# Attention scores: the max-subtraction matmuls of two key tiles grouped into four 32-row matmuls per group

A Trainium2 kernel in raw Bass, reviewed for correctness before it was run.

## The reference

~~~python
import numpy as np
import jax
import jax.numpy as jnp
def _softmax(x, axis=-1):
    return jax.nn.softmax(x, axis=axis)
def _gelu(x):
    return jax.nn.gelu(x, approximate=True)
def _silu(x):
    return jax.nn.silu(x)
def _sigmoid(x):
    return jax.nn.sigmoid(x)
def _layernorm(x, axis=-1, eps=1e-5):
    m = jnp.mean(x, axis=axis, keepdims=True)
    v = jnp.var(x, axis=axis, keepdims=True)
    return (x - m) / jnp.sqrt(v + eps)
def _scatter_add(tgt, idx, src, axis=0):
    return tgt.at[idx].add(src)
def _segment_sum(src, seg, n):
    return jax.ops.segment_sum(src, seg, n)
kernel_name = 'mk_conv_seq_d2_conv_nchw256_01032a'
def setup_inputs(seed: int = 0):
    np.random.seed(seed)
    _w = jnp.asarray
    def _rec_inputs():
        import jax
        import jax.numpy as jnp
        _gk = jax.random.key(seed)
        x = -0.0005207 + 1.001 * jax.random.normal(jax.random.fold_in(_gk, 1), (2, 256, 64, 64), jnp.float32)
        return x
    x = _rec_inputs()
    def _L0_conv_setup():
        import jax, jax.numpy as jnp
        import numpy as np
        GROUPS = 32
        NUM_HEADS = 4
        EPS = 1e-05
        def group_norm(x, weight, bias):
            b, c, h, w = x.shape
            xg = x.reshape(b, GROUPS, c // GROUPS, h, w)
            mu = xg.mean(axis=(2, 3, 4), keepdims=True)
            var = xg.var(axis=(2, 3, 4), keepdims=True)
            xn = ((xg - mu) * jax.lax.rsqrt(var + EPS)).reshape(b, c, h, w)
            return xn * weight[None, :, None, None] + bias[None, :, None, None]
        key = jax.random.key(seed)
        ks = jax.random.split(key, 5)
        B, C, H, W = (2, 256, 64, 64)
        x = jax.random.normal(ks[0], (B, C, H, W), dtype=jnp.float32)
        gn_weight = jnp.ones((C,), dtype=jnp.float32)
        gn_bias = jnp.zeros((C,), dtype=jnp.float32)
        qkv_weight = jax.random.normal(ks[1], (3 * C, C), dtype=jnp.float32) / np.sqrt(C)
        qkv_bias = jax.random.normal(ks[2], (3 * C,), dtype=jnp.float32) * 0.02
        proj_weight = jax.random.normal(ks[3], (C, C), dtype=jnp.float32) / np.sqrt(C)
        proj_bias = jax.random.normal(ks[4], (C,), dtype=jnp.float32) * 0.02
        return {'x': x, 'gn_weight': gn_weight, 'gn_bias': gn_bias, 'qkv_weight': qkv_weight, 'qkv_bias': qkv_bias, 'proj_weight': proj_weight, 'proj_bias': proj_bias}
    _L0_conv_all = _L0_conv_setup()
    _L0_conv_in = {k: v for k, v in _L0_conv_all.items() if k in ('gn_weight', 'gn_bias', 'qkv_weight', 'qkv_bias', 'proj_weight', 'proj_bias', )}
    del _L0_conv_all
    def _L1_conv_setup():
        import jax, jax.numpy as jnp
        import numpy as np
        EPS = 1e-05
        def batch_norm(x, gamma, beta):
            mean = jnp.mean(x, axis=(0, 2, 3), keepdims=True)
            var = jnp.mean((x - mean) ** 2, axis=(0, 2, 3), keepdims=True)
            xhat = (x - mean) * jax.lax.rsqrt(var + EPS)
            return xhat * gamma[None, :, None, None] + beta[None, :, None, None]
        def quantize_w1bit(w):
            E = jax.lax.stop_gradient(jnp.mean(jnp.abs(w)))
            wq = E * jnp.sign(w)
            return w + jax.lax.stop_gradient(wq - w)
        def conv3x3(x, w):
            return jax.lax.conv_general_dilated(x, w, window_strides=(1, 1), padding=((1, 1), (1, 1)), dimension_numbers=('NCHW', 'OIHW', 'NCHW'))
        key = jax.random.key(seed)
        ks = jax.random.split(key, 3)
        B, Cin, Cout, H, W = (32, 256, 256, 56, 56)
        return {'x': jax.random.normal(ks[0], (B, Cin, H, W), jnp.float32), 'gamma0': jnp.ones((Cin,), jnp.float32), 'beta0': jnp.zeros((Cin,), jnp.float32), 'w0': jax.random.normal(ks[1], (Cout, Cin, 3, 3), jnp.float32) * 0.05, 'gamma1': jnp.ones((Cout,), jnp.float32), 'beta1': jnp.zeros((Cout,), jnp.float32), 'w1': jax.random.normal(ks[2], (Cout, Cout, 3, 3), jnp.float32) * 0.05}
    _L1_conv_all = _L1_conv_setup()
    _L1_conv_in = {k: v for k, v in _L1_conv_all.items() if k in ('gamma0', 'beta0', 'w0', 'gamma1', 'beta1', 'w1', )}
    del _L1_conv_all
    return {
        "x": x,
        "L0_conv_gn_weight": _L0_conv_in["gn_weight"],
        "L0_conv_gn_bias": _L0_conv_in["gn_bias"],
        "L0_conv_qkv_weight": _L0_conv_in["qkv_weight"],
        "L0_conv_qkv_bias": _L0_conv_in["qkv_bias"],
        "L0_conv_proj_weight": _L0_conv_in["proj_weight"],
        "L0_conv_proj_bias": _L0_conv_in["proj_bias"],
        "L1_conv_gamma0": _L1_conv_in["gamma0"],
        "L1_conv_beta0": _L1_conv_in["beta0"],
        "L1_conv_w0": _L1_conv_in["w0"],
        "L1_conv_gamma1": _L1_conv_in["gamma1"],
        "L1_conv_beta1": _L1_conv_in["beta1"],
        "L1_conv_w1": _L1_conv_in["w1"],
    }
def reference(x, L0_conv_gn_weight, L0_conv_gn_bias, L0_conv_qkv_weight, L0_conv_qkv_bias, L0_conv_proj_weight, L0_conv_proj_bias, L1_conv_gamma0, L1_conv_beta0, L1_conv_w0, L1_conv_gamma1, L1_conv_beta1, L1_conv_w1):
    import jax
    import jax.numpy as jnp
    def _L0_conv_ref(x, gn_weight, gn_bias, qkv_weight, qkv_bias, proj_weight, proj_bias):
        import jax, jax.numpy as jnp
        import numpy as np
        GROUPS = 32
        NUM_HEADS = 4
        EPS = 1e-05
        def group_norm(x, weight, bias):
            b, c, h, w = x.shape
            xg = x.reshape(b, GROUPS, c // GROUPS, h, w)
            mu = xg.mean(axis=(2, 3, 4), keepdims=True)
            var = xg.var(axis=(2, 3, 4), keepdims=True)
            xn = ((xg - mu) * jax.lax.rsqrt(var + EPS)).reshape(b, c, h, w)
            return xn * weight[None, :, None, None] + bias[None, :, None, None]
        b, c, h, w = x.shape
        nh = NUM_HEADS
        hd = c // nh
        x_in = x
        xn = group_norm(x, gn_weight, gn_bias)
        qkv = jnp.einsum('oc,bchw->bohw', qkv_weight, xn) + qkv_bias[None, :, None, None]
        q, k, v = jnp.split(qkv, 3, axis=1)
        q = q.reshape(b, nh, hd, h * w)
        k = k.reshape(b, nh, hd, h * w)
        v = v.reshape(b, nh, hd, h * w)
        attn = jnp.einsum('bhdk,bhdq->bhkq', q, k) / np.sqrt(hd).astype(np.float32)
        attn = jax.nn.softmax(attn, axis=-1)
        out = jnp.einsum('bhkq,bhdq->bhdk', attn, v).reshape(b, c, h, w)
        out = jnp.einsum('oc,bchw->bohw', proj_weight, out) + proj_bias[None, :, None, None]
        return x_in + out
    def _L1_conv_ref(x, gamma0, beta0, w0, gamma1, beta1, w1):
        import jax, jax.numpy as jnp
        import numpy as np
        EPS = 1e-05
        def batch_norm(x, gamma, beta):
            mean = jnp.mean(x, axis=(0, 2, 3), keepdims=True)
            var = jnp.mean((x - mean) ** 2, axis=(0, 2, 3), keepdims=True)
            xhat = (x - mean) * jax.lax.rsqrt(var + EPS)
            return xhat * gamma[None, :, None, None] + beta[None, :, None, None]
        def quantize_w1bit(w):
            E = jax.lax.stop_gradient(jnp.mean(jnp.abs(w)))
            wq = E * jnp.sign(w)
            return w + jax.lax.stop_gradient(wq - w)
        def conv3x3(x, w):
            return jax.lax.conv_general_dilated(x, w, window_strides=(1, 1), padding=((1, 1), (1, 1)), dimension_numbers=('NCHW', 'OIHW', 'NCHW'))
        out = jax.nn.relu(batch_norm(x, gamma0, beta0))
        shortcut = x
        out = conv3x3(out, quantize_w1bit(w0))
        out = jax.nn.relu(batch_norm(out, gamma1, beta1))
        out = conv3x3(out, quantize_w1bit(w1))
        return out + shortcut
    def _gn(v, G=32, eps=1e-5):
        B_, C_, H_, W_ = v.shape
        g = v.reshape(B_, G, C_ // G, H_, W_)
        m = jnp.mean(g, axis=(2, 3, 4), keepdims=True)
        s = jnp.var(g, axis=(2, 3, 4), keepdims=True)
        return ((g - m) / jnp.sqrt(s + eps)).reshape(v.shape)
    def _ln_c(v, eps=1e-6):
        m = jnp.mean(v, axis=1, keepdims=True)
        s = jnp.var(v, axis=1, keepdims=True)
        return (v - m) / jnp.sqrt(s + eps)
    def _ln_t(v, eps=1e-5):
        m = jnp.mean(v, axis=-1, keepdims=True)
        s = jnp.var(v, axis=-1, keepdims=True)
        return (v - m) / jnp.sqrt(s + eps)
    def _to_tokens(v):
        B_, C_, H_, W_ = v.shape
        return v.reshape(B_, C_, H_ * W_).transpose(0, 2, 1)
    def _from_tokens(t, like):
        B_, C_, H_, W_ = like.shape
        return t.transpose(0, 2, 1).reshape(B_, C_, H_, W_)
    x = _L0_conv_ref(x, L0_conv_gn_weight, L0_conv_gn_bias, L0_conv_qkv_weight, L0_conv_qkv_bias, L0_conv_proj_weight, L0_conv_proj_bias)
    x = _L1_conv_ref(x, L1_conv_gamma0, L1_conv_beta0, L1_conv_w0, L1_conv_gamma1, L1_conv_beta1, L1_conv_w1)
    return x
_drawn_inputs = setup_inputs
def setup_inputs(seed=0):
    import zlib
    import numpy as np
    out = dict(_drawn_inputs(seed))
    spreads = {'L0_conv_gn_weight': (1.0, 0.2),
     'L0_conv_gn_bias': (0.0, 0.1),
     'L1_conv_gamma0': (1.0, 0.2),
     'L1_conv_beta0': (0.0, 0.1),
     'L1_conv_gamma1': (1.0, 0.2),
     'L1_conv_beta1': (0.0, 0.1)}
    factors = {'L0_conv_qkv_bias': 4.161, 'L0_conv_proj_bias': 5.059}
    for name, (base, spread) in spreads.items():
        noise = np.random.default_rng([zlib.crc32(name.encode()), seed]).standard_normal(out[name].shape)
        drawn = base * np.exp(spread * noise) if base else spread * noise
        out[name] = jnp.asarray(drawn.astype(out[name].dtype))
    for name, factor in factors.items():
        out[name] = (out[name] * factor).astype(out[name].dtype)
    return out
~~~

## The kernel before

This version passed the check below.

Parts that the change does not touch are left out, as marked.

~~~python
from contextlib import ExitStack
import numpy as np
import concourse.bass as bass
from concourse import mybir
ALU = mybir.AluOpType
ACT = mybir.ActivationFunctionType
F32 = mybir.dt.float32
F16 = mybir.dt.float16
AX = mybir.AxisListType
RMAX = bass.bass_isa.ReduceOp.max
P = 128
B, C, H, W = 2, 256, 64, 64
CB = C // P
HEADS = 4
HD = C // HEADS
GROUPS = 32
N = H * W
TB = 512
NB = N // TB
KT = N // P
QT = TB // P
UNITS = QT * NB
PBUF = 6
TAPS = 9
PW = W + 2
CR = 2 * TB // W
CT = CR * W
BLOCKS = H // CR
EPS = 1e-5
GN_EPS = BN_EPS = EPS
SHIFT = 32768.0
RANGE = 4096.0
GN_MAX = float(np.sqrt(C // GROUPS * N))
BN_MAX = float(np.sqrt(B * N))
GW, GB, QKVB, PB, BN0, BN1 = 0, 2, 4, 10, 12, 16
NPAR = 20
IDENT, GAVG, MASK = 0, P, 2 * P
NCONST = 2 * P + TB
BLOCKS_A = 2 * B * NB
PER_BATCH = 2 * (NB - 2) + NB
GROUPS_A = KT // 2
MID_AT = (6, 11)
ROWS_AT = GROUPS_A - 1
# ... lines 44 to 50 left out
DVE_HALVES = [kt for kt in range(11, KT - 2) if kt not in (15, 20, 25)]
DIVIDE_AT = {(4, 0): 0, (4, 1): 1, (5, 0): 2, (5, 1): 3}
NP = len(DIVIDE_AT)
PS = TB // NP
SUMS_AT = 2
# ... lines 56 to 59 left out
def build(nc, x, qkv_t, proj_t, w0_t, w1_t, par_d, const_d, out):
    x1_d = nc.dram_tensor("x1_scratch", (B, CB, P, N), F32, kind="Internal").ap()
    with ExitStack() as top:
        def sem(name):
            return top.enter_context(nc.semaphore(name))
        def sb(stack, name, shape, dt=F32):
            return stack.enter_context(nc.sbuf_tensor(name, shape, dt))
        ps = top.enter_context(nc.psum_tensor("ps", [P, 8, TB], F32))
        ps_s = ps[:, 0:4, :].rearrange("p (s h) n -> p s h n", s=2)
        ps_max = ps[:, 4:6, :]
        ps_o = ps[:, 6, :]
# ... lines 71 to 95 left out
        g = Shared()
        g.ps, g.ps_s, g.ps_max, g.ps_o, g.ps_misc, g.par, g.const = ps, ps_s, ps_max, ps_o, ps_misc, par, const
        g.signs0, g.wf, g.wsum, g.y_tile = signs0, wf, wsum, y_tile
        g.y_out, g.w_staged, g.wf_in, g.sign_done, g.wsum_ready = y_out, w_staged, wf_in, sign_done, wsum_ready
# ... lines 100 to 102 left out
        with ExitStack() as first:
            g.own = [slice(0, HD), slice(HD, P)]
            g.shift = sb(first, "shift", [P, P], F16)
            g.m_rows = sb(first, "m_rows", [P, 2, TB], F16)
            g.wst = sb(first, "wst", [P, CB, 3, P])
            g.y32 = sb(first, "y32", [P, 2, 2, TB])
# ... lines 109 to 118 left out
    nc.scalar.activation(g.wf[:], g.wf[:], ACT.Abs,
                         accum_out=g.wsum[:, layer, bass.ds(c, 1)]).then_inc(g.wsum_ready, 1)
def prologue(nc, x, qkv_t, proj_t, w0_t, par_d, const_d, g):
    par, const, ones = g.par, g.const, g.ones
    with ExitStack() as ctx:
        def sem(name):
            return ctx.enter_context(nc.semaphore(name))
        def sb(name, shape, dt=F32):
            return ctx.enter_context(nc.sbuf_tensor(name, shape, dt))
        xf = sb("xf", [P, B * CB, N])
        wq = sb("wq", [P, 2, CB, 3, P])
        wq_abs = sb("wq_abs", [P, 2, CB, 3, P])
        gn_st = sb("gn_st", [P, B * CB, NB, 6])
        mv = sb("mv", [P, B * CB, 2])
        mvg = sb("mvg", [P, B * CB, 2])
        dev = sb("dev", [P, B * CB])
        var = sb("var", [P, B * CB])
        std = sb("std", [P, B * CB])
        tmp = sb("tmp", [P, B * CB])
        spare = sb("spare", [P, B * CB])
        apar = sb("apar", [P, NPAR])
        xnb = sb("xnb", [P, CB])
        cbound = sb("cbound", [P, 2, CB])
        qkb = sb("qkb", [P, 4])
        loc = sb("loc", [P, 4])
        rb = sb("rb", [P, 4])
        par_in, const_in, wq_in, proj_in = sem("par_in"), sem("const_in"), sem("wq_in"), sem("proj_in")
        xf_in = [sem(f"xf_in{i}") for i in range(B * CB)]
        small = sem("small")
        wq_abs_ready, std_ready = sem("wq_abs_ready"), sem("std_ready")
        xnb_ready, mv_ready, dev_ready, var_ready = sem("xnb_ready"), sem("mv_ready"), sem("dev_ready"), sem("var_ready")
        loc_ready, bound_ready = sem("loc_ready"), sem("bound_ready")
        pool_set = sem("pool_set")
        small_mm, gmean_mm, gdev_mm = sem("small_mm"), sem("gmean_mm"), sem("gdev_mm")
        block = ctx.enter_context(nc.Block())
        @block.sync
        def _(sp):
            for i in range(B * CB):
                sp.dma_start(xf[:, i, :], x[i // CB, i % CB]).then_inc(xf_in[i], 16)
            for s in range(2):
                sp.dma_start(g.xn[:, s], x[0, :, :, s * TB:(s + 1) * TB].rearrange("c p n -> p c n")).then_inc(
                    g.xn_in[s], 16)
            sp.dma_start(g.wst[:].rearrange("p c j o -> p (c j o)"), qkv_t[0]).then_inc(g.w_staged, 16)
            sp.dma_start(g.wf[:], w0_t[0]).then_inc(g.wf_in, 16)
        @block.scalar
        def _(act):
            act.dma_start(par[:], par_d).then_inc(par_in, 16)
            act.dma_start(wq[:].rearrange("p h c j o -> p h (c j o)"),
                          qkv_t.rearrange("h p n -> p h n")).then_inc(wq_in, 16)
            act.dma_start(g.proj_w[:], proj_t.rearrange("c p o -> p c o")).then_inc(proj_in, 16)
            act.dma_start(const[:], const_d).then_inc(const_in, 16)
            act.wait_ge(wq_in, 16)
            nc.scalar.activation(wq_abs[:], wq[:], ACT.Abs).then_inc(wq_abs_ready, 1)
            act.wait_ge(var_ready, 1)
            nc.scalar.activation(std[:], var[:], ACT.Sqrt).then_inc(std_ready, 1)
            act.wait_ge(std_ready, 1)
            nc.scalar.activation(spare[:], std[:], ACT.Exp, scale=-1.0)
        @block.gpsimd
        def _(pool):
            nc.gpsimd.memset(ones[:], 1.0).then_inc(pool_set, 1)
            pool.wait_ge(pool_set, 1)
            nc.gpsimd.memset(g.m_rows[:], 0.0).then_inc(pool_set, 1)
            nc.gpsimd.memset(g.shift[:], 0.0).then_inc(pool_set, 1)
            pool.wait_ge(pool_set, 3)
            for h in range(2):
                s0 = g.own[h].start
                nc.gpsimd.memset(g.shift[s0:s0 + QT, :], SHIFT).then_inc(pool_set, 1)
            pool.wait_ge(pool_set, 5)
            pool.wait_ge(loc_ready, 1)
            nc.gpsimd.partition_all_reduce(g.bound[:], loc[:], P, RMAX).then_inc(bound_ready, 1)
        @block.tensor
        def _(pe):
            mm = nc.tensor.matmul
            pe.wait_ge(wq_abs_ready, 1)
            pe.wait_ge(xnb_ready, 1)
            for j in range(2):
                for hp in range(2):
                    for c in range(CB):
                        mm(g.ps_misc[:, 2 * j + hp:2 * j + hp + 1], wq_abs[:, hp, c, j, :], xnb[:, c:c + 1],
                           start=(c == 0), stop=(c == CB - 1))
            pe.wait_ge(proj_in, 16)
            for m in range(CB):
                for c in range(CB):
                    last = mm(g.ps_misc[:, 4 + m:5 + m], g.proj_w[:, c, m * P:(m + 1) * P],
                              par[:, QKVB + 4 + c:QKVB + 5 + c], start=(c == 0), stop=(c == CB - 1))
            last.then_inc(small_mm, 1)
            pe.wait_ge(const_in, 16)
            pe.wait_ge(mv_ready, 1)
            mm(g.ps[:, 1, 0:2 * B * CB], const[:, GAVG:GAVG + P], mv[:].rearrange("p a b -> p (a b)"),
               start=True, stop=True).then_inc(gmean_mm, 1)
            pe.wait_ge(dev_ready, 1)
            mm(g.ps[:, 2, 0:B * CB], const[:, GAVG:GAVG + P], dev[:], start=True, stop=True).then_inc(gdev_mm, 1)
            pe.sem_inc(g.pv_done, 1)
            pe.sem_inc(g.proj_ready, 4)
        @block.vector
        def _(dve):
            steps = [0]
            def step(ins):
                steps[0] += 1
                ins.then_inc(small, 1)
                dve.wait_ge(small, steps[0])
            v = nc.vector
            dve.wait_ge(par_in, 16)
            step(v.scalar_tensor_tensor(out=apar[:], in0=par[:], scalar=-1.0, in1=par[:], op0=ALU.mult, op1=ALU.max))
            v.scalar_tensor_tensor(out=xnb[:], in0=apar[:, GW:GW + 2], scalar=GN_MAX, in1=apar[:, GB:GB + 2],
                                   op0=ALU.mult, op1=ALU.add).then_inc(xnb_ready, 1)
            bn = apar[:, BN0:BN0 + 8].rearrange("p (l k c) -> p l k c", l=2, k=2)
            step(v.scalar_tensor_tensor(out=cbound[:], in0=bn[:, :, 0, :], scalar=BN_MAX, in1=bn[:, :, 1, :],
                                        op0=ALU.mult, op1=ALU.add))
            def stats(i):
                dve.wait_ge(xf_in[i], 16)
                for n in range(NB):
                    last = v.bn_stats(gn_st[:, i, n, :], xf[:, i, n * TB:(n + 1) * TB])
                step(last)
                return v.bn_aggr(mv[:, i, :], gn_st[:, i].rearrange("p n s -> p (n s)"))
            for i in range(B * CB):
                last = stats(i)
            last.then_inc(mv_ready, 1)
            dve.wait_ge(small_mm, 1)
            step(v.tensor_tensor(qkb[:], g.ps_misc[:, 0:4], apar[:, QKVB:QKVB + 4], ALU.add))
            step(v.tensor_tensor(g.proj_bias[:], g.ps_misc[:, 4:6], par[:, PB:PB + 2], ALU.add))
            step(v.tensor_reduce(loc[:, 0:2], qkb[:].rearrange("p (j h) -> p j h", j=2), AX.X, ALU.max))
            v.tensor_reduce(loc[:, 2:4], cbound[:], AX.X, ALU.max).then_inc(loc_ready, 1)
            dve.wait_ge(gmean_mm, 1)
            step(v.tensor_copy(mvg[:].rearrange("p a b -> p (a b)"), g.ps[:, 1, 0:2 * B * CB]))
            step(v.tensor_tensor(tmp[:], mv[:, :, 0], mvg[:, :, 0], ALU.subtract))
            v.tensor_tensor(dev[:], tmp[:], tmp[:], ALU.mult).then_inc(dev_ready, 1)
            dve.wait_ge(bound_ready, 1)
            step(v.tensor_scalar(g.bound[:], g.bound[:], 1e-6, None, ALU.max))
            step(v.reciprocal(rb[:], g.bound[:]))
            step(v.tensor_scalar(g.fscale[:], rb[:], RANGE, None, ALU.mult))
            step(v.tensor_scalar(g.exp_scale[:], g.bound[:, 0:1], g.bound[:, 1:2], 1.0 / (RANGE * RANGE * HD ** 0.5),
# ... lines 251 to 258 left out
            for b in range(B):
                s = slice(b * CB, (b + 1) * CB)
                step(v.tensor_tensor(g.gn_a[:, s], var[:, s], par[:, GW:GW + 2], ALU.mult))
                step(v.tensor_tensor(tmp[:, s], mvg[:, s, 0], g.gn_a[:, s], ALU.mult))
                step(v.tensor_tensor(g.gn_b[:, s], par[:, GB:GB + 2], tmp[:, s], ALU.subtract))
            dve.sem_inc(g.x_used, 2)
def attention(nc, x, qkv_t, w0_t, x1_d, g):
    xt, y32, wst, x1t = g.xt, g.y32, g.wst, g.y_tile
    own, xn, shift, m_rows = g.own, g.xn, g.shift, g.m_rows
    ident = g.const[:, IDENT:IDENT + P]
    mask = g.const[0:QT, MASK:MASK + TB].rearrange("p (a n) -> p a n", a=QT)
    with ExitStack() as ctx:
        def sem(name):
            return ctx.enter_context(nc.semaphore(name))
        def sb(name, shape, dt=F32):
            return ctx.enter_context(nc.sbuf_tensor(name, shape, dt))
# ... lines 275 to 283 left out
        m_part = sb("m_part", [P, 2, UNITS])
        m_max = sb("m_max", [P, 2 * QT])
        m_neg = sb("m_neg", [P, 2 * QT])
        ps_v = [g.ps_o, g.ps_misc]
        acc_dve = g.ps_misc
# ... lines 289 to 293 left out
        v_copied = sem("v_copied")
        s_ready = sem("s_ready")
        exp_done = sem("exp_done")
        dve_add, pool_add = sem("dve_add"), sem("pool_add")
# ... lines 298 to 306 left out
        m_rows_ready = sem("m_rows_ready")
        m_rows_done = sem("m_rows_done")
        out_ready = sem("out_ready")
        x1_ready = sem("x1_ready")
# ... lines 311 to 316 left out
        def _(sp):
# ... lines 318 to 323 left out
            for b in range(B):
# ... lines 325 to 347 left out
                for s in range(2):
                    store(b, NB - 2 + s, s)
        @block.gpsimd
        def _(pool):
            def split(b, hp, n2, s):
                pn = (b * 2 + hp) * NB + n2 * 2 + s
                pool.wait_ge(g.pv_done, 1 + (b * 2 + hp) * (NB * KT))
                pool.wait_ge(hi_ready, pn * 2 + 1)
                nc.gpsimd.tensor_tensor(q_lo[:, cols(n2 * 2 + s)], y32[:, s, 0], q_hi[:, cols(n2 * 2 + s)],
                                        ALU.subtract).then_inc(qlo_done, 1)
            def split_k(b, hp, n2, s):
                pn = (b * 2 + hp) * NB + n2 * 2 + s
                pool.wait_ge(hi_ready, pn * 2 + 2)
                nc.gpsimd.tensor_tensor(k_lo[:, cols(n2 * 2 + s)], y32[:, s, 1], k_hi[:, cols(n2 * 2 + s)],
                                        ALU.subtract).then_inc(klo_done, 1)
            def normalize_input(b, hp, n2, s):
# ... lines 364 to 369 left out
                for c in range(CB):
                    nc.gpsimd.tensor_scalar(xn[:, s, c], xt[:, s, c], pair_gn[:, 0, c:c + 1], pair_gn[:, 1, c:c + 1],
                                            ALU.mult, ALU.add).then_inc(xn_ready, 1)
                pool.wait_ge(xn_ready, (pn + 1) * CB)
                pool.wait_ge(g.x_used, b * PER_BATCH + hp * (NB - 2) + n2 * 2 + s)
                pool.sem_inc(g.x_used, 1)
            def sums(it):
                acc = acc_pool[:, it % 2]
                for kt in range(KT):
# ... lines 379 to 381 left out
                    if kt == 0:
                        if it >= 2:
                            pool.wait_ge(sum_ready, it - 1)
                        nc.gpsimd.tensor_copy(acc, tile).then_inc(pool_add, 1)
                        continue
                    pool.wait_ge(pool_add, n)
                    part = slice(TB, 2 * TB) if kt in DVE_HALVES else slice(0, 2 * TB)
                    nc.gpsimd.tensor_tensor(acc[:, part], acc[:, part], tile[:, part], ALU.add).then_inc(pool_add, 1)
                pool.wait_ge(pool_add, (it + 1) * KT)
                pool.wait_ge(half_copied, it + 1)
                nc.gpsimd.tensor_tensor(acc[:, 0:TB], acc[:, 0:TB], half_sum[:], ALU.add).then_inc(tot_ready, 1)
            pool.sem_inc(qlo_done, 2)
            pool.sem_inc(klo_done, 2)
            for b in range(B):
                for hp in range(2):
# ... lines 397 to 403 left out
                    for s in range(2):
                        split(b, hp, NB // 2 - 1, s)
                        split_k(b, hp, NB // 2 - 1, s)
                    for qb in range(NB):
                        sums(pair * NB + qb)
        @block.scalar
        def _(act):
            def project(b, hp, n2, s):
                pn = (b * 2 + hp) * NB + n2 * 2 + s
                for j in range(2):
                    act.wait_ge(g.proj_ready, 4 + pn * 3 + j + 1)
                    act.wait_ge(klo_done if j else qlo_done, 1 + pn)
                    nc.scalar.activation(y32[:, s, j], g.ps_s[:, s, j], ACT.Identity,
                                         bias=pair_bias[:, j:j + 1],
                                         scale=g.fscale[:, j:j + 1]).then_inc(y_ready, 1)
# ... lines 419 to 421 left out
            def softmax(it, first, last):
                for kt in range(KT):
                    n = it * KT + kt
                    act.wait_ge(s_ready, n + 1)
                    if n >= PBUF:
                        old = n - PBUF
                        act.wait_ge(g.pv_done, 1 + (old + 1))
                        act.wait_ge(pool_add, old + 1)
                        if old % KT in DVE_HALVES:
                            act.wait_ge(dve_add, halves_until(old // KT, old % KT))
                    nc.scalar.activation(prob[:, n % PBUF], g.ps_s[:, kt % 2].rearrange("p h n -> p (h n)"),
                                         ACT.Exp, scale=g.exp_scale[:]).then_inc(exp_done, 1)
                    if kt == 1 and not first:
# ... lines 435 to 450 left out
            for b in range(B):
                for hp in range(2):
# ... lines 453 to 465 left out
                    for n2 in range(NB // 2):
                        for s in range(2):
                            project(b, hp, n2, s)
                    for qb in range(NB):
                        softmax(it0 + qb, qb == 0, qb == NB - 1)
                sign_weights(nc, act, g, g.signs0, 0, b)
        @block.tensor
        def _(pe):
            mm = nc.tensor.matmul
            def project(b, hp, n2, s, maxima):
                it0 = (b * 2 + hp) * NB
# ... lines 477 to 482 left out
                for j in range(2):
                    for c in range(CB):
                        ins = mm(g.ps_s[:, s, j], wst[:, c, j, :], xn[:, s, c, :], start=(c == 0), stop=(c == CB - 1))
                        if c == CB - 1:
                            ins.then_inc(g.proj_ready, 1)
                        if maxima and c:
                            first_maxima(it0, n2 - 1, s, [j])
                pe.wait_ge(v_copied, 1 + pn)
                if not maxima:
                    pe.wait_ge(norm_done if s else o_copied, it0 * NP + NP if s else it0 + 1)
                for t in range(QT):
                    for c in range(CB):
                        last = mm(ps_v[s][:, t * P:(t + 1) * P], xn[:, s, c, t * P:(t + 1) * P], wst[:, c, 2, :],
                                  start=(c == 0), stop=(c == CB - 1))
                    if maxima and t == 1:
                        first_maxima(it0, n2 - 1, s, [2])
                last.then_inc(g.proj_ready, 1)
                if maxima:
                    first_maxima(it0, n2 - 1, s, [3])
            def first_maxima(it, n2, s, units):
                kb = n2 * 2 + s
                if units[0] == 0:
                    pe.wait_ge(hi_ready, 2 * (it + kb + 1))
                for t in units:
                    pe.wait_ge(mx_used, 1 + it * UNITS + kb * QT + t)
                    for h in range(2):
                        last = mm(g.ps_max[:, h], q_hi[own[h], t * P:(t + 1) * P],
                                  k_hi[own[h], kb * TB:(kb + 1) * TB], start=True, stop=True)
                    last.then_inc(mx_ready, 1)
            def next_maxima(it, qb, units):
                for u in units:
                    t, kb = u // NB, u % NB
                    pe.wait_ge(mx_used, 1 + it * UNITS + u)
                    for h in range(2):
                        last = mm(g.ps_max[:, h], q_hi[own[h], qb * TB + t * P:qb * TB + (t + 1) * P],
                                  k_hi[own[h], kb * TB:(kb + 1) * TB], start=True, stop=True)
                    last.then_inc(mx_ready, 1)
            def max_rows(it):
                pe.wait_ge(m_neg_ready, it + 1)
                for h in range(2):
                    last = mm(g.ps_max[0:QT, 1, h * P:(h + 1) * P], m_neg[:, h * QT:(h + 1) * QT], ident,
                              start=True, stop=True)
                last.then_inc(m_rows_ready, 1)
            def column_sums(it):
                pe.wait_ge(tot_ready, it + 1)
                for h in range(2):
                    last = mm(g.ps_misc[own[h], :], g.ones[:, 0:HD], acc_pool[:, it % 2, h * TB:(h + 1) * TB],
                              start=True, stop=True)
                last.then_inc(sum_ready, 1)
            def values(n):
                pe.wait_ge(exp_done, n + 1)
                kt = n % KT
                for h in range(2):
                    last = mm(g.ps_o[own[h], :], vals[:, kt, own[h]], prob[:, n % PBUF, h * TB:(h + 1) * TB],
                              start=(kt == 0), stop=(kt == KT - 1))
                last.then_inc(g.pv_done, 1)
            def scores(it, qb, kt, first):
                if kt >= 2 or not first:
                    pe.wait_ge(exp_done, it * KT + (kt - 1))
                keys = slice(kt * P, (kt + 1) * P)
                for k, q in ((k_hi, q_hi), (k_lo, q_hi), (k_hi, q_lo)):
                    for h in range(2):
                        mm(g.ps_s[:, kt % 2, h], k[own[h], keys], q[own[h], cols(qb)], start=(k is k_hi and q is q_hi),
                           stop=False)
                if kt == 0:
                    pe.wait_ge(m_rows_done, (it + 1) * 2)
                for h in range(2):
                    last = mm(g.ps_s[:, kt % 2, h], shift[own[h]], m_rows[own[h], qb % 2], start=False, stop=True)
                last.then_inc(s_ready, 1)
            def query_block(it, qb):
                first, last = qb == 0, qb == NB - 1
                for group in range(GROUPS_A):
                    kt = 2 * group
                    mid, early, late = ([], [], []) if last else units_of(group)
                    scores(it, qb, kt, first)
                    next_maxima(it + 1, qb + 1, mid)
                    scores(it, qb, kt + 1, first)
                    next_maxima(it + 1, qb + 1, early)
                    if group == ROWS_AT and not last:
                        max_rows(it + 1)
                    if group == 1 and not first:
                        pe.wait_ge(o_copied, it + 1)
                    if group or not first:
                        for old in (kt - 2, kt - 1):
                            values(it * KT + old)
                    if group == SUMS_AT and not first:
                        column_sums(it - 1)
                    next_maxima(it + 1, qb + 1, late)
                if last:
                    for old in (KT - 2, KT - 1):
                        values(it * KT + old)
            def output_projection(b, n2, s, later):
                pe.wait_ge(norm_done, b * (2 * NB * NP) + (2 * NB - later + 1) * NP)
                pe.wait_ge(x1_ready, (b * NB + n2 * 2 + s + 1) * CB)
                for m in range(CB):
                    for c in range(CB):
                        last = mm(g.ps_s[:, s, m], g.proj_w[:, c, m * P:(m + 1) * P],
                                  o_all[:, c, cols(n2 * 2 + s)], start=(c == 0), stop=(c == CB - 1))
                last.then_inc(out_ready, 1)
            for b in range(0, B):
                for hp in range(0, 2):
                    pair = b * 2 + hp
                    it0 = pair * NB
                    for s in range(2):
                        project(b, hp, 0, s, False)
                    for n2 in range(1, NB // 2):
                        for s in range(2):
                            project(b, hp, n2, s, True)
                    for s in range(2):
                        first_maxima(it0, NB // 2 - 1, s, range(QT))
                    pe.wait_ge(klo_done, 2 + it0 + NB)
                    pe.wait_ge(qlo_done, 2 + it0 + NB)
                    pe.wait_ge(v_copied, 2 + it0 + NB)
                    max_rows(it0)
                    for qb in range(NB):
                        query_block(it0 + qb, qb)
                    column_sums(it0 + (NB - 1))
                for n2 in range(0, NB // 2 - 1):
                    for s in range(2):
                        output_projection(b, n2, s, 1)
                output_projection(b, NB // 2 - 1, 0, 1)
                output_projection(b, NB // 2 - 1, 1, 0)
        @block.vector
        def _(dve):
            v = nc.vector
            dve.sem_inc(v_copied, 2)
            dve.sem_inc(norm_done, NP)
            dve.sem_inc(mx_used, 1)
            dve.sem_inc(x1_ready, 2 * CB)
            dve.sem_inc(x1_used, 2 * CB)
            for s in range(2):
                dve.sem_inc(g.y_out[s], 16)
            def copy_v(b, hp, n2, s):
                pn = (b * 2 + hp) * NB + n2 * 2 + s
                dve.wait_ge(g.proj_ready, 4 + (pn + 1) * 3)
                v.tensor_copy(vals[:, bass.ds((n2 * 2 + s) * QT, QT), :],
                              ps_v[s].rearrange("p (t d) -> p t d", t=QT)).then_inc(v_copied, 1)
            def first_maxima(it, n2, s, units):
                for t in units:
                    dve.wait_ge(mx_ready, it * UNITS + (n2 * 2 + s) * QT + (t + 1))
                    v.tensor_reduce(m_part[:, :, t * NB + (n2 * 2 + s)], g.ps_max, AX.X, ALU.max).then_inc(mx_used, 1)
            def project_step(b, hp, n2, s):
                it0 = (b * 2 + hp) * NB
                before = (n2 - 1 + s, 1 - s)
                first_maxima(it0, n2 - 1, s, [0])
                copy_v(b, hp, *before)
                first_maxima(it0, n2 - 1, s, [1])
                first_maxima(it0, n2 - 1, s, [2, 3])
            def next_maxima(it, units):
                for u in units:
                    dve.wait_ge(mx_ready, it * UNITS + (u + 1))
                    v.tensor_reduce(m_part[:, :, u], g.ps_max, AX.X, ALU.max).then_inc(mx_used, 1)
            def negate_max(it):
                dve.wait_ge(mx_used, 1 + it * UNITS + UNITS)
                v.tensor_reduce(m_max[:], m_part[:].rearrange("p h (t k) -> p (h t) k", k=NB), AX.X,
                                ALU.max).then_inc(m_max_done, 1)
                dve.wait_ge(m_max_done, it + 1)
                v.tensor_scalar(m_neg[:], m_max[:], -1.0 / SHIFT, None, ALU.mult).then_inc(m_neg_ready, 1)
            def write_max_rows(it, slot):
                dve.wait_ge(m_rows_ready, it + 1)
                for h in range(2):
                    s0 = own[h].start
                    v.tensor_tensor(m_rows[s0:s0 + QT, slot].rearrange("p (a n) -> p a n", a=QT),
                                    g.ps_max[0:QT, 1, h * P:(h + 1) * P].unsqueeze(1).to_broadcast([QT, QT, P]),
                                    mask, ALU.mult).then_inc(m_rows_done, 1)
            def invert(it, part):
                if part == 0:
                    dve.wait_ge(sum_ready, it + 1)
                c = slice(part * PS, (part + 1) * PS)
                v.reciprocal(g.ps_misc[:, c], g.ps_misc[:, c]).then_inc(rec_ready, 1)
            def normalize(it, part):
                if part == 0:
                    dve.wait_ge(o_copied, it + 2)
                hp, qb = it // NB % 2, it % NB
                c = slice(part * PS, (part + 1) * PS)
                dve.wait_ge(rec_ready, it * NP + (part + 1))
                v.tensor_tensor(o_all[:, hp, qb * TB + part * PS:qb * TB + (part + 1) * PS], o_raw[:, c],
                                g.ps_misc[:, c], ALU.mult).then_inc(norm_done, 1)
            def divide(it, part):
                if part:
                    normalize(it, part - 1)
                invert(it, part)
                if part == NP - 1:
                    normalize(it, part)
            def add_half(it, kt):
                if kt not in DVE_HALVES:
                    return
                done = halves_until(it, kt)
                dve.wait_ge(exp_done, it * KT + (kt + 1))
                tile = prob[:, (it * KT + kt) % PBUF, 0:TB]
                if kt == DVE_HALVES[0]:
                    if it % NB:
                        dve.wait_ge(norm_done, (it + 1) * NP)
                    v.tensor_copy(acc_dve, tile).then_inc(dve_add, 1)
                else:
                    dve.wait_ge(dve_add, done - 1)
                    v.tensor_tensor(acc_dve, acc_dve, tile, ALU.add).then_inc(dve_add, 1)
            def query_block(it, qb):
                first, last = qb == 0, qb == NB - 1
                for group in range(GROUPS_A):
                    mid, early, late = ([], [], []) if last else units_of(group)
                    next_maxima(it + 1, mid)
                    next_maxima(it + 1, early)
                    if group == ROWS_AT and not last:
                        write_max_rows(it + 1, (qb + 1) % 2)
                    if group:
                        add_half(it, 2 * group - 1)
                    if (group, 0) in DIVIDE_AT and not first:
                        divide(it - 1, DIVIDE_AT[group, 0])
                    next_maxima(it + 1, late)
                    if group == ROWS_AT - 1 and not last:
                        negate_max(it + 1)
                    add_half(it, 2 * group)
                    if (group, 1) in DIVIDE_AT and not first:
                        divide(it - 1, DIVIDE_AT[group, 1])
                if last:
                    for part in range(NP):
                        divide(it, part)
            def residual(b, n2, s):
                nn = b * NB + n2 * 2 + s
                dve.wait_ge(out_ready, nn + 1)
                dve.wait_ge(g.x_in[s], b * (8 * PER_BATCH) + 16 * (NB - 2) + (n2 + 1) * 16)
                dve.wait_ge(g.y_out[s], 16 * (b * (NB // 2) + n2 + 1))
                dve.wait_ge(x1_used, (nn + 1) * CB)
                for m in range(CB):
                    v.scalar_tensor_tensor(out=x1t[:, s, m], in0=g.ps_s[:, s, m],
                                           scalar=g.proj_bias[:, m:m + 1], in1=xt[:, s, m],
                                           op0=ALU.add, op1=ALU.add).then_inc(x1_ready, 1)
# ... lines 711 to 717 left out
            for b in range(B):
                for hp in range(2):
# ... lines 720 to 725 left out
                    for s in range(2):
                        first_maxima(it0, NB // 2 - 1, s, range(QT))
                    negate_max(it0)
                    write_max_rows(it0, 0)
                    for qb in range(NB):
                        query_block(it0 + qb, qb)
                for n2 in range(NB // 2):
                    for s in range(2):
                        residual(b, n2, s)
                        statistics(b, n2, s)
def convolutions(nc, x1_d, w1_t, out, g):
    with ExitStack() as ctx:
        def sem(name):
            return ctx.enter_context(nc.semaphore(name))
        def sb(name, shape, dt=F32):
            return ctx.enter_context(nc.sbuf_tensor(name, shape, dt))
# ... lines 742 to 781 left out
        def slot_rows(k):
            b, q, first, end = where(k)
            return slice(first - (q * CR - 1), end - (q * CR - 1))
        @block.sync
        def _(sp):
# ... lines 787 to 817 left out
            for s in range(2):
                sp.wait_ge(res_out[s], 16 * B * BLOCKS // 2)
        @block.gpsimd
        def _(pool):
            edges = parts[:].rearrange("p s c h k r w -> p (s c h k r) w")
            nc.gpsimd.memset(edges[:, :, 0:1], 0.0).then_inc(border, 1)
            nc.gpsimd.memset(edges[:, :, PW - 1:PW], 0.0).then_inc(border, 1)
            for l in range(2):
                for c in range(CB):
# ... lines 827 to 829 left out
                    base = (l * CB + c) * 3
                    nc.gpsimd.tensor_tensor(minus, g0, g2, ALU.add).then_inc(wmid_step, 1)
                    pool.wait_ge(wmid_step, base + 1)
                    nc.gpsimd.tensor_tensor(plus, minus, g1, ALU.add).then_inc(wmid_step, 1)
                    pool.wait_ge(wmid_step, base + 2)
                    nc.gpsimd.tensor_tensor(minus, minus, g1, ALU.subtract).then_inc(wmid_step, 1)
            for k in range(B * BLOCKS):
                b, q, _, _ = where(k)
                pool.wait_ge(res_in[k % 2], 16 * (k // 2 + 1))
                for m in range(CB):
                    pool.wait_ge(conv_evac, CB + (B * BLOCKS + k) * CB + m + 1)
                    nc.gpsimd.tensor_tensor(res[k % 2][:, m], res[k % 2][:, m], hid[:, m, b, q * CT:(q + 1) * CT],
                                            ALU.add).then_inc(res_done, 1)
        @block.scalar
# ... lines 844 to 1015 left out
def constants():
# ... lines 1017 to 1019 left out
    c[:, GAVG:GAVG + P] = np.kron(np.eye(P // size), np.ones((size, size))) / size
    for t in range(QT):
        c[t, MASK + t * P:MASK + (t + 1) * P] = 1.0
    return c
def columns(*vectors):
    return np.ascontiguousarray(np.concatenate([np.asarray(v).reshape(-1, P) for v in vectors]).T)
def kernel(**inputs):
# ... lines 1027 to 1039 left out
    }
    nc = bacc.Bacc("TRN2", target_bir_lowering=False, num_devices=1)
    args = [nc.dram_tensor(f"in_{k}", v.shape, F32, kind="ExternalInput").ap() for k, v in arrays.items()]
    args.append(nc.dram_tensor("out_y", (B, CB, P, N), F32, kind="ExternalOutput").ap())
# ... lines 1044 to 1047 left out
~~~

## The change

The per-query maximum is subtracted inside PSUM by a small matmul of `shift` against `m_rows`, which used to run as two 64-row matmuls for every key tile. The new version keeps a copy of one head's maximum rows in each of the four 32-partition quarters and issues the subtraction once per pair of key tiles. Four matmuls on four different row groups write four different PSUM banks, so the array can overlap them. `s_ready` then rises by two per group, and the set-up memsets and the vector engine's row writes are widened to four quarters.

~~~diff
--- before.py
+++ after.py
@@ -179,12 +179,11 @@
             pool.wait_ge(pool_set, 1)
             nc.gpsimd.memset(g.m_rows[:], 0.0).then_inc(pool_set, 1)
             nc.gpsimd.memset(g.shift[:], 0.0).then_inc(pool_set, 1)
             pool.wait_ge(pool_set, 3)
-            for h in range(2):
-                s0 = g.own[h].start
-                nc.gpsimd.memset(g.shift[s0:s0 + QT, :], SHIFT).then_inc(pool_set, 1)
-            pool.wait_ge(pool_set, 5)
+            for r in range(4):
+                nc.gpsimd.memset(g.shift[32 * r:32 * r + QT, :], SHIFT).then_inc(pool_set, 1)
+            pool.wait_ge(pool_set, 7)
             pool.wait_ge(loc_ready, 1)
             nc.gpsimd.partition_all_reduce(g.bound[:], loc[:], P, RMAX).then_inc(bound_ready, 1)
         @block.tensor
         def _(pe):
@@ -543,13 +542,15 @@
                 for k, q in ((k_hi, q_hi), (k_lo, q_hi), (k_hi, q_lo)):
                     for h in range(2):
                         mm(g.ps_s[:, kt % 2, h], k[own[h], keys], q[own[h], cols(qb)], start=(k is k_hi and q is q_hi),
                            stop=False)
+            def shifts(it, qb, kt):
                 if kt == 0:
-                    pe.wait_ge(m_rows_done, (it + 1) * 2)
-                for h in range(2):
-                    last = mm(g.ps_s[:, kt % 2, h], shift[own[h]], m_rows[own[h], qb % 2], start=False, stop=True)
-                last.then_inc(s_ready, 1)
+                    pe.wait_ge(m_rows_done, (it + 1) * 4)
+                for r in range(4):
+                    quarter = slice(32 * r, 32 * r + 32)
+                    last = mm(g.ps_s[:, r // 2, r % 2], shift[quarter], m_rows[quarter, qb % 2], start=False, stop=True)
+                last.then_inc(s_ready, 2)
             def query_block(it, qb):
                 first, last = qb == 0, qb == NB - 1
                 for group in range(GROUPS_A):
                     kt = 2 * group
@@ -557,8 +558,9 @@
                     scores(it, qb, kt, first)
                     next_maxima(it + 1, qb + 1, mid)
                     scores(it, qb, kt + 1, first)
                     next_maxima(it + 1, qb + 1, early)
+                    shifts(it, qb, kt)
                     if group == ROWS_AT and not last:
                         max_rows(it + 1)
                     if group == 1 and not first:
                         pe.wait_ge(o_copied, it + 1)
@@ -639,10 +641,10 @@
                 dve.wait_ge(m_max_done, it + 1)
                 v.tensor_scalar(m_neg[:], m_max[:], -1.0 / SHIFT, None, ALU.mult).then_inc(m_neg_ready, 1)
             def write_max_rows(it, slot):
                 dve.wait_ge(m_rows_ready, it + 1)
-                for h in range(2):
-                    s0 = own[h].start
+                for r in range(4):
+                    s0, h = 32 * r, r % 2
                     v.tensor_tensor(m_rows[s0:s0 + QT, slot].rearrange("p (a n) -> p a n", a=QT),
                                     g.ps_max[0:QT, 1, h * P:(h + 1) * P].unsqueeze(1).to_broadcast([QT, QT, P]),
                                     mask, ALU.mult).then_inc(m_rows_done, 1)
             def invert(it, part):
~~~

## The check

The check is the build for the chip, then a run in the instruction-level simulator with its race detector on. The run must end, and the outputs must be finite and agree with the reference within bounds. The ways it can end:

A. it passes
B. a data race: two accesses to the same memory (SBUF, PSUM or DRAM) that nothing orders, a PSUM bank conflict among them
C. a semaphore race: a wait that different increments can meet, or an increment or clear that is not ordered with a wait and can change what the wait sees
D. deadlock or hang: instructions wait on each other for ever, whether the build finds the cycle, the simulator stops, or the run times out
E. NaN or inf turns up in an output or on the way
F. wrong values: finite, but they differ from the reference by more than the check allows
G. a read of memory that was never written or still holds another tile's data, or an access out of bounds
H. the build refuses the kernel: no space, an operand or instruction that the hardware rules do not allow, or a check of the builder such as low-precision accumulation
I. the chip stops the program with an error

## The review, before the run

**Layout of the quarters.** Bank index `[r // 2, r % 2]` means key-tile parity `r // 2` and head `r % 2`. `write_max_rows` uses `s0, h = 32 * r, r % 2`, so quarter r holds the head that its bank needs. `shift` and `m_rows` are zeroed whole, and only rows `32*r` to `32*r+QT` become nonzero, so each 32-row contraction sums the same four products as before. Start partitions 0/32/64/96 are legal tile rows. Safe.

**Accumulation.** Each score bank is opened by the `k_hi`/`q_hi` matmul with `start=True` and closed by its shift matmul. The maxima issued in between open groups only in banks 4 and 5. Safe.

**Counts.**
- `pool_set`: 1 + 2 + 4 = 7, matching the wait.
- `m_rows_done`: four per block, waited at `(it + 1) * 4`.
- `s_ready`: 2 × 16 = 32 = KT per block, and ACT waits for `n + 1`. An increment of 2 on a matmul is unusual, which leaves a small build risk.

**Deadlock.** `scores(kt + 1)` waits for the exp of `kt - 1`, whose shift was issued one group earlier. The exp of tile 2g+1 needs the values matmul of tile 2g-5, issued in group g-2. DVE's `add_half(it, 2 * group)` comes after the late maxima, which PE issues after `shifts`. No cycle.

**`m_rows` slot reuse.** `write_max_rows(it + 1)` waits for `m_rows_ready`. PE raises that after all of this block's shifts, and the slots alternate. Safe.

**`ps_max`, banks 4 and 5.** `max_rows` writes `g.ps_max[0:QT, 1, ...]`. DVE reads that in `write_max_rows`, and the next maxima matmuls overwrite all of `g.ps_max[:, h]`.

The maxima wait on `mx_used >= 1 + it * UNITS + u`. Apart from the seed of 1, only the `tensor_reduce` instructions raise `mx_used`; `write_max_rows` does not. Take block 0, where PE calls `next_maxima(1, 1, ...)`. For u = 0 the wait is 1 + 32 = 33. DVE reaches 33 with the last reduce of block 0, before `negate_max(0)` and `write_max_rows(0, 0)`. This wait therefore says nothing about the row reads.

In the old code PE was held by `pe.wait_ge(m_rows_done, (it + 1) * 2)` inside `scores` at `kt == 0`. That stood ahead of every maxima matmul of the block, so it also protected bank 5. The wait now sits in `shifts`, which runs after `next_maxima(..., mid)` and `next_maxima(..., early)`.

The question is whether group 0 has an early unit. `units_of` is not shown. There are 32 units, and `negate_max` runs in group 14, so they must fit in groups 0 to 14. One early and one late unit per group give 30, and `MID_AT = (6, 11)` adds two, which makes exactly 32. Group 0 then has early unit 0.

On the first block of a pair, `scores` takes no wait at all for kt 0 and 1. PE goes from `max_rows` through twelve score matmuls straight into writing banks 4 and 5. DVE may still be in its row reads, which are now four instead of two.

On later blocks `exp_done` covers the previous block's exps. The `dve_add` and `pool_add` waits shown for those exps do not reach the row write of group 15. Even if a hidden ACT wait did order those blocks, qb == 0 has no such path.

This is PE writing against DVE reading in one bank and quadrant with nothing ordering them. The PSUM page of the Trainium skill calls for a semaphore guard by bank and quadrant in this situation. Wrong maxima would follow, but the race detector should speak first.

**Least trust:** the place of the `m_rows_done` wait relative to the early maxima of group 0.

A 9%, B 83%, C 1%, D 2%, E 1%, F 2%, G 0.5%, H 1%, I 0.5%

Forecast: B

## The result

The version failed with a data race.

~~~text
PsumBankConflict: PSUM bank conflict (core 0): DVE READ(ps) and the earlier PE WRITE(ps) both use PSUM bank 5, partitions 0-31, and nothing orders them: the earlier instruction is PE instruction #190 and engine DVE is only synchronized with PE instructions through #176. Two engines may not access one 2048-byte PSUM bank within the same 32-partition quadrant at the same time, reads included and whether or not their bytes overlap (here partitions 0-127 on PE and 0-3 on DVE): the bank is one single-ported RAM per partition and the hardware does not arbitrate. On trn2 the NEFF runs to completion and NRT reports TRAINIUM_NC_ERROR_TYPE_PSUM_COLLISION (NRT_EXEC_COMPLETED_WITH_ERR, code 1004), a colliding read can return corrupted data and a colliding Activation or DVE write is mostly dropped; measured for every pairing of a PE write, an Activation read or write and a DVE read or write in one block, clean across quadrants and across banks. Order the two with a semaphore wait, or put them on different banks. (neuron-cc's scheduler fences such pairs, in a pass concourse does not run; Tile serializes the accesses to each PSUM bank.)
Prior Instruction I-9499 :  PE Matmult out=[dt.float32@ps_set+2560:[[4096, 128], [1, 512]]] in=[dt.float16@k_hi_set+262144:[[4096, 64], [1, 512]], dt.float16@q_hi_set+262656:[[4096, 64], [1, 128]]] start_tensor_calc=True stop_tensor_calc=True tile_size=(64, 128) tile_position=(64, 0)  update:S[mx_ready]++1
Current Instruction I-25609 : DVE TensorTensor wait:S[m_rows_ready]>=1 out=[dt.float16@m_rows_set:[[1024, 4], [1, 512]]] in=[dt.float32@ps_set+2560:[[4096, 4], [0, 4], [1, 128]], dt.float32@const_set+256:[[768, 4], [1, 512]]] op=AluOpType.mult  update:S[m_rows_done]++1
~~~

## The repair

A later version passed the same check. Against the failing version:

~~~diff
--- before.py
+++ after.py
@@ -552,20 +552,20 @@
                 last.then_inc(s_ready, 2)
             def query_block(it, qb):
                 first, last = qb == 0, qb == NB - 1
                 for group in range(GROUPS_A):
                     kt = 2 * group
                     mid, early, late = ([], [], []) if last else units_of(group)
                     scores(it, qb, kt, first)
                     next_maxima(it + 1, qb + 1, mid)
                     scores(it, qb, kt + 1, first)
+                    shifts(it, qb, kt)
                     next_maxima(it + 1, qb + 1, early)
-                    shifts(it, qb, kt)
                     if group == ROWS_AT and not last:
                         max_rows(it + 1)
                     if group == 1 and not first:
                         pe.wait_ge(o_copied, it + 1)
                     if group or not first:
                         for old in (kt - 2, kt - 1):
                             values(it * KT + old)
                     if group == SUMS_AT and not first:
                         column_sums(it - 1)
~~~

## Why

**The fault.** The change moved the wait on the row writes. Before it, `pe.wait_ge(m_rows_done, (it + 1) * 2)` stood inside `scores` at `kt == 0`, ahead of every maxima matmul of the block. After it, the wait stands inside `shifts`, and `query_block` calls `shifts(it, qb, kt)` after `next_maxima(it + 1, qb + 1, early)`. Besides feeding the shift matmuls, the wait had held back the next write of bank 5.

**Who uses bank 5.** `ps_max` is banks 4 and 5. `max_rows` writes the rows into `g.ps_max[0:QT, 1, ...]`, which is bank 5. `write_max_rows` reads them from there. A maxima matmul with h = 1 overwrites the whole of bank 5. Bank 4 holds no rows, so the h = 0 maxima matmul does not meet these reads.

**Why the other wait does not help.** The maxima matmuls wait for `mx_used >= 1 + it * UNITS + u`. For unit 0 of block 1 that is 1 + 32 + 0 = 33. The seed of 1 plus the 32 reductions of block 0 reach 33 before `negate_max(0)`, and therefore before `max_rows(0)` on PE. `write_max_rows` raises only `m_rows_done`. On the first block of a pair, `scores` takes no wait for kt 0 and 1, because of `if kt >= 2 or not first`.

**The message, counted out.**
- The DVE instruction waits for `m_rows_ready >= 1`, so it is block 0. Its output begins at offset 0 of `m_rows` and its input at 2560 = 5 × 512. It is therefore the r = 0 write of `write_max_rows(0, 0)`.
- The PE instruction writes bank 5 from row position 64, so h = 1. Its `q_hi` offset is 262656 = 64 × 4096 + 512, which is column 512. `first_maxima` stops at column 384 + 127, so this is `next_maxima` with `qb + 1` equal to 1 and t = 0. The `k_hi` offset gives kb = 0. It is unit 0.
- The numbers 176 and 190 fit as well. Take 176 as the last matmul of `max_rows(0)`. Six matmuls for each of two `scores` calls reach 188, and the two matmuls of the unit are 189 and 190. That also places unit 0 in the `early` list of group 0, since a `mid` unit would come after only six score matmuls.

DVE knows PE through 176, by `m_rows_ready`. PE has waited for nothing that DVE does after that. The two accesses are unordered.

**The repair.** It swaps two lines, so that `shifts` precedes the early maxima. In group 0, PE now waits for `m_rows_done >= 4 * (it + 1)` before it touches bank 5. That count is reached only when all four row writes of the block have completed. PE runs in order, so every later maxima matmul follows those reads. `MID_AT = (6, 11)` suggests that group 0 has no mid unit, and the count above agrees. This cures the fault: a semaphore now stands between the reads and the overwrite.

For this fault the order in group 0 is what matters, because the wait is taken only at `kt == 0`. In the other groups the swap merely changes PE's issue order. The four quarters, the `pool_set` count of 7 and the increment of 2 on `s_ready` stay as they were, and they passed. Moving only the wait line ahead of the early maxima, with the shift matmuls left behind them, should also order the pair (not run).

**Not settled.** One report is printed, and it concerns block 0, so nothing shown tells whether the later blocks of a pair raced too. There, with `qb > 0`, `scores` waits on `exp_done`. The printed waits of those exps do not reach the row write of group 15, but some ACT lines are left out.

## On a chip

Yes, if the two accesses overlap in time: the tool message and the page "PSUM — Partial Sum Buffer" of the Trainium skill say that a PE write and a DVE read of one bank and quadrant raise a collision error with status 1004 and can return wrong read data. By the code, a maxima matmul that merely came first would also replace the rows with raw scores before DVE copied them. Whether the timing on a chip would bring this about was not run.

## The review in hindsight

The review forecast B and named the place. The deciding step was to ask what else the moved wait had protected: "That stood ahead of every maxima matmul of the block, so it also protected bank 5." It had already closed the alternative guard with numbers, showing that `mx_used` reaches 33 before `write_max_rows(0, 0)`. It also saw that the first block of a pair has no wait in `scores`.

`units_of` was not printed, so the review counted 30 units from early and late plus two from `MID_AT` to infer an early unit 0 in group 0. The message agrees: 190 − 176 = 14 is twelve score matmuls and two maxima matmuls.

The review says that PE goes straight into writing banks 4 and 5, which is true of the two matmuls of a unit. The rows lie only in bank 5, so of those two matmuls the h = 1 one collides with the row reads.

## What to carry to other kernels

When a wait moves, list every instruction it used to precede on that engine, not only the one that consumes the data. A wait placed for a read of fresh data may also be the only thing that keeps a PSUM bank from being overwritten while another engine reads it. Where a bank serves two purposes, check that the waits ahead of its reuse cover every reader; here the wait on `mx_used` counted the reductions but not the row reads. Work the first trip separately, because waits that cover later trips may be skipped there.
